# A change to a kernel

A Trainium2 kernel in raw Bass. Each change is traced through the code before it is run; then its result is given, and at the end why.

## The inputs

The reference program's inputs, by name, type and shape:

~~~text
x: float32 [3125, 96]
src: int32 [103125]
dst: int32 [103125]
edge_attr_32: float32 [103125, 32]
L0_gnn_W: float32 [3, 96, 96]
L0_gnn_att_src: float32 [3, 4, 24]
L0_gnn_att_dst: float32 [3, 4, 24]
L0_gnn_bias: float32 [3, 96]
L1_gnn_W1: float32 [96, 96]
L1_gnn_b1: float32 [96]
L1_gnn_W2: float32 [96, 96]
L1_gnn_b2: float32 [96]
L1_gnn_gamma: float32 [96]
L1_gnn_beta: float32 [96]
L1_gnn_eps: float32 [1]
L2_gnn_qW: float32 [96, 96]
L2_gnn_kW: float32 [96, 96]
L2_gnn_vW: float32 [96, 96]
L3_gnn_We: float32 [32, 96]
L3_gnn_be: float32 [96]
L3_gnn_W1: float32 [96, 96]
L3_gnn_b1: float32 [96]
L3_gnn_W2: float32 [96, 96]
L3_gnn_b2: float32 [96]
L3_gnn_gamma: float32 [96]
L3_gnn_beta: float32 [96]
~~~

## The kernel

This version passes the check below. Parts that the changes do not touch are left out, as marked.

~~~python
import math
import concourse.bass as bass
from concourse import mybir
from contextlib import ExitStack, nullcontext
N, D, E, ED, HEADS, LAYERS = 3125, 96, 103125, 32, 4, 3
DH = D // HEADS
P = 128
NT = -(-N // P)
NP = NT * P
NFULL = N // P
NREST = N - NFULL * P
ET = -(-E // P)
EREST = E - (P - 1) * ET
G = 13
NG = ET // G
BT = 5
NB = NT // BT
BW = BT * P
HW = BW // 2
VW = 32
# ... lines 21 to 28 left out
RANK_T = 2 * RANK_BANK
TB = 16
GROUP_ROWS = TB * P
SORTED_TILES = -(-(ET + BINS) // TB) * TB
SORTED_GROUPS = SORTED_TILES // TB
RW = ED + 2
LONE = 6
T_CHUNKS = -(-ET // P)
# ... lines 37 to 45 stand in the diff
LN_EPS = BN_EPS = 1e-5
SLOPE = 0.2
BIG = 1e30
f32, bf16, i32, u16 = mybir.dt.float32, mybir.dt.bfloat16, mybir.dt.int32, mybir.dt.uint16
ALU = mybir.AluOpType
ACT = mybir.ActivationFunctionType
AX = mybir.AxisListType
def bcast_rows(ap, n):
    return ap.unsqueeze(0).to_broadcast([n, ap.shape[0]])
# ... lines 55 to 72 left out
def program(nc, a, out):
    ctx = ExitStack()
    with ctx:
        sb = lambda n, s, d=f32: ctx.enter_context(nc.sbuf_tensor(n, s, d))
# ... lines 77 to 80 left out
        edges = {"slot": nc.dram_tensor("edge_slot", [P, ET], i32), "ends": nc.dram_tensor("edge_ends", [P, ET, 2], f32),
                 "column": nc.dram_tensor("tile_column", [T_CHUNKS * P, 1], i32), "need": nc.dram_tensor("tile_need", [T_CHUNKS * P, 1], i32),
                 "early": nc.dram_tensor("early_rows", [EARLY_GROUPS * P, TB * D], f32),
# ... lines 84 to 129 left out
def begin(nc, a, x, ident, wext, arow, counts, edges, project):
    ctx = ExitStack()
    with ctx:
        ctx.enter_context(nc.cleanup_on_exit())
        sb = lambda n, s, d=f32: ctx.enter_context(nc.sbuf_tensor("pl" + n, s, d))
        sem = lambda n: nc.alloc_semaphore("st" + n)
# ... lines 136 to 140 left out
        earlier = sb("earlier", [P, P])
        before, ones, ident_b = (sb(n, [P, P], bf16) for n in ("before", "ones", "ident_b"))
# ... lines 143 to 147 left out
        same = sb("same", [P, G, P], bf16)
# ... lines 149 to 176 left out
        with nc.Block() as block:
            @block.sync
            def _(sp):
# ... lines 180 to 182 left out
                sp.dma_start(x[0:NREST, NFULL, :], a["x"][NFULL * P:N, :]).then_inc(loaded, 16)
                sp.wait_ge(padded, 2)
                for ap, t in ((a["src"], src_i), (a["dst"], dst_i)):
                    for lo, hi in ((0, 112), (112, P - 1)):
                        sp.dma_start(t[lo:hi, :], ap[lo * ET:hi * ET].rearrange("(p t) -> p t", t=ET)).then_inc(loaded, 16)
                    sp.dma_start(t[P - 1:P, 0:EREST], ap[(P - 1) * ET:E].rearrange("(p t) -> p t", p=1)).then_inc(loaded, 16)
                sp.wait_ge(zeros_set, 1)
                for part, done in zip(counts, zeroed):
# ... lines 191 to 193 left out
                    sp.dma_start(part[NP * NP:NP * NP + P, :], zeros[:, 0:1]).then_inc(done, 16)
# ... lines 195 to 221 left out
            def _(dve):
# ... lines 223 to 231 left out
                nc.vector.memset(unused_row[:, :, ED:ED + 1], -1.0).then_inc(row_made, 1)
# ... lines 233 to 242 left out
            def _(pool):
                for t in range(ET):
# ... lines 245 to 252 left out
                    nc.gpsimd.indirect_dma_start(counts[w][:, :], bass.IndirectOffsetOnAxis(ap=cell_slot[:, g % 2, j:j + 1], axis=0),
                                                 cell_add[:, g % 2, j:j + 1], None, compute_op=ALU.add).then_inc(added[w], 16)
# ... lines 255 to 307 left out
            def _(dve):
# ... lines 309 to 314 left out
                nc.vector.scalar_tensor_tensor(cell[:], cell[:], float(NP), slot_f[:], ALU.mult, ALU.add).then_inc(cells_made, 1)
# ... lines 316 to 321 left out
                def count(g):
# ... lines 323 to 325 left out
                    nc.vector.tensor_tensor(same[:], rows[:, 0:G * P].rearrange("p (t c) -> p t c", c=P),
                                            key.unsqueeze(2).to_broadcast([P, G, P]), ALU.is_equal).then_inc(rows_free, 1)
# ... lines 328 to 354 left out
                def members(out, t, m, done):
                    return nc.vector.tensor_tensor(out, bin_f[:, t:t + m].unsqueeze(2).to_broadcast([P, m, BINS]), bin_ps.unsqueeze(1).to_broadcast([P, m, BINS]),
                                                   ALU.is_equal).then_inc(done, 1)
# ... lines 358 to 367 left out
                def keep_histogram():
                    dve.wait_ge(counted, T_CHUNKS)
                    part = ET - (T_CHUNKS - 1) * P
# ... lines 371 to 428 left out
def transpose_and_project(nc, tag, cur, ident, xT, project=None, outer=None, entry=None):
    ctx = ExitStack()
    with ctx:
        if outer is None:
            ctx.enter_context(nc.cleanup_on_exit())
        sb = lambda n, s, d=f32: ctx.enter_context(nc.sbuf_tensor(tag + n, s, d))
        sem = lambda n: nc.alloc_semaphore(tag + n)
# ... lines 436 to 481 left out
def gat_project(nc, a, layer, cur, ident, xT, hx, wext, arow, att, outer=None, entry=None):
    WE = D + 2 * HEADS
    def project(ctx, block, sem, sb):
# ... lines 485 to 490 left out
        def start(dve):
# ... lines 492 to 494 left out
            for k in range(2):
                step(nc.vector.tensor_tensor(prod[:, k, :], wext[:, 0:D], arow[:, k, :], ALU.mult))
                nc.vector.reduce_sum(wext[:, D + k * HEADS:D + (k + 1) * HEADS], prod[:, k, :].rearrange("p (h c) -> p h c", c=DH),
                                     axis=AX.X).then_inc(weights_made, 1)
# ... lines 499 to 506 left out
def make_tables(nc, a, ident, halves_rows, log_counts, edges):
    ctx = ExitStack()
    with ctx:
        ctx.enter_context(nc.cleanup_on_exit())
        sb = lambda n, s, d=f32: ctx.enter_context(nc.sbuf_tensor("mt" + n, s, d))
        sem = lambda n: nc.alloc_semaphore("mt" + n)
# ... lines 513 to 582 left out
def source_rows(nc, tag, xT, wext, src_row, outer=None, projected=None):
    ctx = ExitStack()
    with ctx:
        if outer is None:
            ctx.enter_context(nc.cleanup_on_exit())
        sem = lambda n: nc.alloc_semaphore(tag + n)
        ps = ctx.enter_context(nc.psum_tensor(tag + "ps", [P, 4, 512], f32))
        row_ready, row_kept = sem("row_ready"), sem("row_kept")
        chunks = [(h, c, min(512, NP - c)) for h in range(HEADS) for c in range(0, NP, 512)]
# ... lines 592 to 606 left out
def edge_scatter(nc, ctx, a, edges, tag, first, last):
    sb = lambda n, s, d=f32: ctx.enter_context(nc.sbuf_tensor(tag + n, s, d))
    sem = lambda n: nc.alloc_semaphore(tag + n)
# ... lines 610 to 655 left out
def gat_attend(nc, a, layer, ident, hx, att, src_row, log_counts, y, edges, wext, arow):
    ctx = ExitStack()
    tag = f"ga{layer}"
    with ctx:
        ctx.enter_context(nc.cleanup_on_exit())
        sb = lambda n, s, d=f32: ctx.enter_context(nc.sbuf_tensor(tag + n, s, d))
        sem = lambda n: nc.alloc_semaphore(tag + n)
# ... lines 663 to 667 left out
        RUN_TILES = (9, 8, 8)
        RUN_FIRST = (0, 9, 17)
        RW_MAX = RUN_TILES[0] * P
        FOUR = P // VW
# ... lines 672 to 674 left out
        M_BUFS = 4
        E_BUFS = 3
        AHEAD = 2
        L_BUFS = AHEAD + 1
# ... lines 679 to 725 left out
        bias = sb("bias", [P, D])
# ... lines 727 to 749 left out
        o_kept, o_turned, out_steps = (sem(n) for n in ("o_kept", "o_turned", "out_steps"))
# ... lines 751 to 774 left out
        with nc.Block() as block:
            @block.sync
            def _(sp):
                if project:
                    load_gat_weights(sp, a, layer, wext, arow, w_loaded)
                sp.dma_start(bias[:], bcast_rows(a["L0_gnn_bias"][layer], P)).then_inc(bias_loaded, 16)
                for _, _, load in loads:
# ... lines 782 to 785 left out
                    else:
# ... lines 787 to 789 left out
                        row, first, width = (block_first[j] + q) * P, RUN_FIRST[c] * P, RUN_TILES[c] * P
                        sp.dma_start(mask[:, k, 0:width], log_counts[row:row + P, first:first + width]).then_inc(mask_loaded[k], 16)
            @block.gpsimd
            def _(pool):
                scattering = scatter(pool)
                def add_masks(r):
                    j, c, h = runs[r]
                    first, width = RUN_FIRST[c] * P, RUN_TILES[c] * P
                    for i, q in enumerate(added_tiles(j)):
                        row = (block_first[j] + q) * P
                        pool.wait_ge(clamped, add_count[r] + i + 1)
                        pool.dma_start(logit[:, r % L_BUFS, q, 0:width], log_counts[row:row + P, first:first + width], accum_op=ALU.add).then_inc(mask_added[r % L_BUFS], 16)
# ... lines 802 to 813 left out
            def _(dve):
                nc.vector.reduce_sum(fold[:], ident[:].rearrange("p (e c) -> p c e", c=VW), axis=AX.X).then_inc(fold_made, 1)
                if project:
                    dve.wait_ge(w_loaded, 48)
                    for k in range(2):
                        nc.vector.tensor_tensor(prod[:, k, :], wext[:, 0:D], arow[:, k, :], ALU.mult).then_inc(prod_made, 1)
                    for k in range(2):
                        dve.wait_ge(prod_made, k + 1)
                        nc.vector.reduce_sum(wext[:, D + k * HEADS:D + (k + 1) * HEADS], prod[:, k, :].rearrange("p (h c) -> p h c", c=DH),
                                             axis=AX.X).then_inc(weights_made, 1)
                def node_terms():
# ... lines 825 to 828 left out
                    nc.vector.tensor_scalar(dst_less[:], att[:, :, HEADS:2 * HEADS], -1.0 / (1.0 - SLOPE), None, ALU.add).then_inc(setup, 1)
                    dve.wait_ge(setup, 1)
                def maximum(n):
# ... lines 832 to 839 left out
                    nc.vector.tensor_tensor_reduce(out=unused[:], in0=near[:, f, :], in1=src_row[:, h, f * HALF:(f + 1) * HALF], scale=1.0, scalar=LOWEST,
                                                   op0=ALU.add, op1=ALU.max, accum_out=top[:, q, h, f:f + 1]).then_inc(max_done, 1)
# ... lines 842 to 851 left out
                def clamp(r, q):
# ... lines 853 to 856 left out
                    nc.vector.tensor_scalar(logit[:, r % L_BUFS, q, 0:width], src_row[:, h, first:first + width], dst_bias[:, j % 2, q, h:h + 1],
                                            low_bias[:, j % 2, q, h:h + 1], ALU.add, ALU.max).then_inc(clamped, 1)
                def finish_logit(r, q):
# ... lines 860 to 862 left out
                    part = logit[:, r % L_BUFS, q, 0:width]
                    nc.vector.scalar_tensor_tensor(part, src_row[:, h, first:first + width], least[:, block_first[j] + q, h:h + 1], part, ALU.max, ALU.add).then_inc(logit_ready, 1)
# ... lines 865 to 907 left out
            def _(act):
                if project:
                    for n, (t, k) in enumerate(turn_groups):
                        act.wait_ge(x_turned, n + 1)
                        nc.scalar.activation(xT[:, t * P:(t + k) * P], psE[0:D, n % E_BUFS, 0:k * P], ACT.Copy).then_inc(x_kept, 1)
                    for n, (h, c) in enumerate(row_chunks):
                        act.wait_ge(row_ready, n + 1)
                        nc.scalar.activation(src_row[:, h, c:c + RC], psO[:, n % HEADS, 0:RC], ACT.Copy, scale=1.0 - SLOPE).then_inc(row_kept, 1)
                    for n, (t, k) in enumerate(turn_groups):
# ... lines 917 to 920 left out
                        nc.scalar.activation(att[:, t:t + k, :], ps[:, :, D:WE], ACT.Copy).then_inc(kept, 1)
                act.wait_ge(setup, 1)
                def add_bias(r, q):
# ... lines 924 to 930 left out
                    nc.scalar.activation(logit[:, r % L_BUFS, q, 0:width], mask[:, k, 0:width], ACT.Identity, bias=dst_bias[:, j % 2, q, h:h + 1]).then_inc(act_biased, 1)
                def keep_output(r):
# ... lines 933 to 936 left out
                    nc.scalar.activation(o_sb[:, h, 0:width], psO[:, h, 0:width], ACT.Copy).then_inc(o_kept, 1)
# ... lines 938 to 940 left out
                for u, (r, t) in enumerate(units):
# ... lines 942 to 950 left out
                    nc.scalar.activation(prob[:, u % P_BUFS, 0:width], psE[:, u % E_BUFS, 0:width], ACT.Exp, bias=src_fifth[:, tile(r, t), h:h + 1]).then_inc(exp_ready, 1)
# ... lines 952 to 955 left out
            def _(pe):
                if project:
# ... lines 958 to 965 left out
                    for n, (h, c) in enumerate(row_chunks):
                        if n >= HEADS:
                            pe.wait_ge(row_kept, n - HEADS + 1)
                        nc.tensor.matmul(psO[:, n % HEADS, 0:RC], wext[:, D + h:D + h + 1].to_broadcast([D, P]), xT[:, c:c + RC], start=True, stop=True).then_inc(row_ready, 1)
# ... lines 970 to 978 left out
                def turn_output(j):
                    pe.wait_ge(o_kept, HEADS * (j + 1))
# ... lines 981 to 985 left out
                def values(v):
# ... lines 987 to 992 left out
                    if c == 0 and t == FOUR - 1 and j:
                        pe.wait_ge(o_kept, HEADS * (j - 1) + h + 1)
                    for w in range(v - t % FOUR, v + 1):
                        s = units[w][1]
                        row = (s % FOUR) * VW
# ... lines 998 to 1018 left out
def layer_norm(nc, tag, x, y):
    ctx = ExitStack()
    with ctx:
        ctx.enter_context(nc.cleanup_on_exit())
        sb = lambda n, s, d=f32: ctx.enter_context(nc.sbuf_tensor(tag + n, s, d))
        sem = lambda n: nc.alloc_semaphore(tag + n)
        mean, var = sb("mean", [P, NT]), sb("var", [P, NT])
        steps, var_ready, std_ready = (sem(n) for n in ("steps", "var_ready", "std_ready"))
        with nc.Block() as block:
            @block.vector
            def _(dve):
# ... lines 1030 to 1037 left out
                nc.vector.tensor_scalar(var[:], var[:], 1.0 / D, LN_EPS, ALU.mult, ALU.add).then_inc(var_ready, 1)
                dve.wait_ge(std_ready, 1)
                step(nc.vector.reciprocal(var[:], var[:]))
                step(nc.vector.tensor_tensor(x[:], x[:], over(var), ALU.mult))
            @block.scalar
            def _(act):
                act.wait_ge(var_ready, 1)
                nc.scalar.activation(var[:], var[:], ACT.Sqrt).then_inc(std_ready, 1)
def gin_pool(nc, a, x, xT, halves_rows):
    ctx = ExitStack()
    with ctx:
        ctx.enter_context(nc.cleanup_on_exit())
        sb = lambda n, s, d=f32: ctx.enter_context(nc.sbuf_tensor("gin" + n, s, d))
        sem = lambda n: nc.alloc_semaphore("gin" + n)
# ... lines 1052 to 1058 left out
        pieces = [(j, k) for j in range(NB) for k in range(NB)]
        with nc.Block() as block:
            @block.sync
            def _(sp):
                sp.dma_start(eps[:], bcast_rows(a["L1_gnn_eps"], D)).then_inc(eps_loaded, 16)
                for n, (j, k) in enumerate(pieces):
                    if n >= RING:
                        sp.wait_ge(summed, n - RING + 1)
                    for w, part in enumerate(halves_rows):
                        sp.dma_start(half[:, n % RING, w], part[k * BW:(k + 1) * BW, j * BW:(j + 1) * BW].rearrange("(t p) c -> p t c", p=P)).then_inc(loaded[n % RING], 16)
# ... lines 1069 to 1080 left out
            def _(dve):
                def add_parts(n):
# ... lines 1083 to 1085 left out
                    nc.vector.tensor_tensor(cnt[:, n % RING], half[:, n % RING, 0], half[:, n % RING, 1], ALU.add).then_inc(summed, 1)
                def keep(j):
                    dve.wait_ge(used, NB * (j + 1))
                    block_T = xT[:, j * BW:(j + 1) * BW].rearrange("p (f c) -> p f c", f=2)
                    nc.vector.scalar_tensor_tensor(block_T, block_T, eps[:, 0:1], ps[:, j % 2, :, 0:HW], ALU.mult, ALU.add).then_inc(kept, 1)
                dve.wait_ge(eps_loaded, 16)
                nc.vector.tensor_scalar(eps[:], eps[:], 1.0, None, ALU.add).then_inc(eps_made, 1)
# ... lines 1093 to 1096 left out
                        keep(j - 1)
                keep(NB - 1)
def mlp_norm(nc, a, layer, ident, xT, y):
    ctx = ExitStack()
    with ctx:
        ctx.enter_context(nc.cleanup_on_exit())
        sb = lambda n, s, d=f32: ctx.enter_context(nc.sbuf_tensor(layer + n, s, d))
        sem = lambda n: nc.alloc_semaphore(layer + n)
# ... lines 1105 to 1111 stand in the diff
        multiplied = [sem(f"multiplied{k}") for k in range(2)]
        acted = [sem(f"acted{k}") for k in range(2)]
        normed = sem("normed")
        chunks = [(c, min(512, NP - c)) for c in range(0, NP, 512)]
        groups = [(t, min(4, NT - t)) for t in range(0, NT, 4)]
        with nc.Block() as block:
            @block.sync
            def _(sp):
                for k in range(2):
                    sp.dma_start(w[:, k, :], a[f"{layer}_W{k + 1}"]).then_inc(loaded, 16)
                for k, name in enumerate(("b1", "b2", "gamma", "beta")):
                    sp.dma_start(vec[:, k:k + 1], a[f"{layer}_{name}"].unsqueeze(1)).then_inc(loaded, 16)
            @block.tensor
            def _(pe):
                pe.wait_ge(loaded, 96)
                for k, src in ((0, xT), (1, z1)):
                    for n, (c, m) in enumerate(chunks):
                        if k == 1:
                            pe.wait_ge(acted[0], n + 1)
# ... lines 1131 to 1138 stand in the diff
                        last = nc.tensor.transpose(psY[:, n % 2, j * D:(j + 1) * D], z1[:, (t + j) * P:(t + j + 1) * P], ident[0:D, 0:D])
                    last.then_inc(turned, 1)
            @block.scalar
            def _(act):
                act.wait_ge(loaded, 96)
                for k, dst, func in ((0, z1, ACT.Relu), (1, z2, ACT.Identity)):
                    for n, (c, m) in enumerate(chunks):
                        act.wait_ge(multiplied[k], n + 1)
                        nc.scalar.activation(dst[:, c:c + m], ps[k][:, n % 2, 0:m], func, bias=vec[:, k:k + 1]).then_inc(acted[k], 1)
# ... lines 1148 to 1167 stand in the diff
def value_project(nc, a, x, ident, xT, hx):
    def project(ctx, block, sem, sb):
        wv = sb("wv", [D, D])
        w_loaded, steps = sem("w_loaded"), sem("steps")
        @block.sync
        def _(sp):
            sp.dma_start(wv[:], a["L2_gnn_vW"]).then_inc(w_loaded, 16)
        def start(dve):
# ... lines 1176 to 1184 left out
def project_heads(nc, a, xT, heads_T):
    ctx = ExitStack()
    with ctx:
        ctx.enter_context(nc.cleanup_on_exit())
        sb = lambda n, s, d=f32: ctx.enter_context(nc.sbuf_tensor("ph" + n, s, d))
        sem = lambda n: nc.alloc_semaphore("ph" + n)
# ... lines 1191 to 1194 left out
        with nc.Block() as block:
# ... lines 1196 to 1208 left out
            def _(act):
                for n, (w, c, m) in enumerate(jobs):
                    if w == 0:
                        act.wait_ge(projected, n + 1)
                        nc.scalar.activation(heads_T["k"][:, c:c + m], ps[:, n % 4, 0:m], ACT.Copy).then_inc(kept_k, 1)
# ... lines 1214 to 1220 left out
def dot_and_messages(nc, a, x, ident, xT, hx, log_counts, y, xtab, edges):
    value_project(nc, a, x, ident, xT, hx)
    ctx = ExitStack()
    with ctx:
        sb = lambda n, s, d=f32: ctx.enter_context(nc.sbuf_tensor("dot" + n, s, d))
# ... lines 1226 to 1228 left out
        sem = lambda n: nc.alloc_semaphore("dot" + n)
# ... lines 1230 to 1239 left out
        banks = ctx.enter_context(nc.psum_tensor("dotbanks", [P, 8, 512], f32))
# ... lines 1241 to 1245 left out
        o_kept, o_turned, out_steps = (sem(n) for n in ("o_kept", "o_turned", "out_steps"))
        TILES = NB * NT
# ... lines 1248 to 1254 left out
        turns_of.append(("output", NB - 1))
# ... lines 1256 to 1271 left out
        norm_steps, var_ready, std_ready, xe_made, filled, x_stored = (sem(n) for n in ("norm_steps", "var_ready", "std_ready", "xe_made", "filled", "x_stored"))
        norm_parts = (slice(0, FIRST), slice(FIRST, NT))
        esb = lambda n, s, d=f32: ctx.enter_context(nc.sbuf_tensor("em" + n, s, d))
        esem = lambda n: nc.alloc_semaphore("em" + n)
        ROWS = 5
        XG = 4
        E_BUFS = W_BUFS
        M_BUFS = 3
        CT = 4
        NCH = TB // CT
        BANKS = NT // BANK_BLOCKS
        chunks_in = lambda g: (min((g + 1) * TB, USED_TILES) - g * TB) // CT
        visits = [0, 1]
        for e in range(2, EARLY_GROUPS):
            visits += [EARLY_GROUPS + 2 * (e - 2), EARLY_GROUPS + 2 * (e - 2) + 1, e]
        visits += range(EARLY_GROUPS + 2 * (EARLY_GROUPS - 2), SORTED_GROUPS)
        assert sorted(visits) == list(range(SORTED_GROUPS))
        chunks = [(i, g, c) for i, g in enumerate(visits) for c in range(chunks_in(g))]
        CHUNKS = len(chunks)
# ... lines 1291 to 1294 left out
        src_uses = lambda k: len(range(k, SORTED_GROUPS, ROWS))
        be = esb("be", [P, D])
        we = esb("we", [P, CT, D])
        zero = esb("zero", [P, 512], bf16)
        local_id = esb("local_id", [P, P])
        column = esb("column", [1, SORTED_TILES], i32)
        need = esb("need", [1, EARLY_GROUPS * TB], i32)
        row = esb("row", [P, ROWS, TB, RW])
        src = esb("src", [P, SORTED_GROUPS, TB], i32)
        feat = esb("feat", [P, 2, TB, ED])
        featT = esb("featT", [P, 2, NCH, P])
        xg = esb("xg", [P, XG, TB, D])
        msg = esb("msg", [P, M_BUFS, CT, D])
        same = esb("same", [P, M_BUFS, CT, P])
        early_in = work[:, :, :, :].rearrange("p k h c -> p k (h c)")[:, :, 0:TB * D].rearrange("p k (t d) -> p k t d", d=D)
# ... lines 1310 to 1318 stand in the diff
        early_loaded = [esem(f"early_loaded{k}") for k in range(E_BUFS)]
        src_made, feat_packed, feat_turned, feat_kept, pre_ready, raw_ready, msg_ready, same_ready, summed = (
            esem(n) for n in ("src_made", "feat_packed", "feat_turned", "feat_kept", "pre_ready", "raw_ready", "msg_ready", "same_ready", "summed"))
        sorted_groups = edges["sorted"][:, :].rearrange("(g p k) w -> g p (k w)", p=P, k=TB)
        scatter, _ = edge_scatter(nc, ctx, a, edges, "dots", *DOT_GROUPS)
        visit_row = lambda i: (row_loaded[i % ROWS], 16 * (src_uses(i % ROWS) + i // ROWS + 1))
        with nc.Block() as block:
            @block.sync
            def _(sp):
                sp.dma_start(be[:], bcast_rows(a["L3_gnn_be"], P)).then_inc(be_loaded, 16)
                sp.dma_start(column[:], edges["column"][0:SORTED_TILES, :].rearrange("t o -> o t")).then_inc(column_loaded, 16)
                sp.dma_start(need[:], edges["need"][0:EARLY_GROUPS * TB, :].rearrange("t o -> o t")).then_inc(need_loaded, 16)
                sp.wait_ge(we_cleared, 1)
                for k in range(CT):
                    sp.dma_start(we[k * ED:(k + 1) * ED, k, :], a["L3_gnn_We"]).then_inc(we_loaded, 16)
                sp.wait_ge(scattering, 1)
                for g in range(SORTED_GROUPS):
                    if g >= ROWS:
                        sp.wait_ge(src_made, g - ROWS + 1)
                    sp.dma_start(row[:, g % ROWS, :, :].rearrange("p k w -> p (k w)"), sorted_groups[g]).then_inc(row_loaded[g % ROWS], 16)
                def load_row(i):
                    sp.dma_start(row[:, i % ROWS, :, :].rearrange("p k w -> p (k w)"), sorted_groups[visits[i]]).then_inc(row_loaded[i % ROWS], 16)
                sp.wait_ge(src_made, SORTED_GROUPS)
                for i in range(ROWS):
                    load_row(i)
                sp.dma_start(xtab[FIRST * P:NP, :].rearrange("(t p) d -> p t d", p=P), x[:, FIRST:NT, :]).then_inc(filled, 16)
                sp.wait_ge(xe_made, 1)
                sp.wait_ge(filled, 16)
                sp.dma_start(xtab[0:FIRST * P, :].rearrange("(t p) d -> p t d", p=P), y[:, 0:FIRST, :]).then_inc(x_stored, 16)
                def load_early(g):
                    if g < E_BUFS:
                        sp.wait_ge(prob_used, TILES)
                    else:
                        sp.wait_ge(raw_ready, visit_end[visit_of[g - E_BUFS] + 1])
# ... lines 1353 to 1359 stand in the diff
                        sp.wait_ge(gathered[g % XG][c], 16 * CT * (g // XG + 1))
                    sp.dma_start(edges["early"][g * P:(g + 1) * P, :], xg[:, g % XG, :, :].rearrange("p k d -> p (k d)")).then_inc(early_stored[g % XG], 16)
                for i, g in enumerate(visits):
                    if i >= ROWS:
                        sp.wait_ge(same_ready, visit_end[i - ROWS + 1])
                        sp.wait_ge(feat_packed, i - ROWS + 1)
                        load_row(i)
                    if 2 <= g < EARLY_GROUPS:
                        load_early(g)
            @block.gpsimd
            def _(pool):
                nc.gpsimd.iota(local_id[:], pattern=[[1, P]], base=0, channel_multiplier=0, allow_small_or_imprecise_dtypes=True).then_inc(id_made, 1)
                for _ in scatter(pool):
                    pass
                pool.sem_inc(scattering, 1)
                for g in range(SORTED_GROUPS):
                    pool.wait_ge(row_loaded[g % ROWS], 16 * (g // ROWS + 1))
                    nc.gpsimd.tensor_copy(src[:, g, :], row[:, g % ROWS, :, ED + 1]).then_inc(src_made, 1)
                pool.wait_ge(src_made, SORTED_GROUPS)
                pool.wait_ge(need_loaded, 16)
                for g in range(SORTED_GROUPS):
                    h = g % XG
                    if g < EARLY_GROUPS:
                        held(pool, need_met, x_stored, pool.value_load(need[0:1, g * TB + TB - 1:(g + 1) * TB], min_val=16, max_val=32))
                    elif g == EARLY_GROUPS:
                        pool.wait_ge(x_stored, 32)
                    before = g - XG
                    if 0 <= before < EARLY_GROUPS:
                        pool.wait_ge(early_stored[h], 16 * (before // XG + 1))
                    for c in range(chunks_in(g)):
                        if before >= EARLY_GROUPS:
                            pool.wait_ge(raw_ready, visit_end[visit_of[before]] + c + 1)
                        for t in range(c * CT, (c + 1) * CT):
                            nc.gpsimd.indirect_dma_start(xg[:, h, t, :], None, xtab[:, :],
                                                         bass.IndirectOffsetOnAxis(ap=src[:, g, t:t + 1], axis=0)).then_inc(gathered[h][c], 16)
            @block.tensor
            def _(pe):
# ... lines 1397 to 1416 left out
                def turn_output(j):
                    pe.wait_ge(o_kept, j + 1)
# ... lines 1419 to 1432 left out
                pe.wait_ge(out_steps, OUT * NB)
                pe.wait_ge(zero_made, 1)
                for k in range(BANKS):
                    nc.tensor.matmul(ps_a[:, k, :], zero[:, 0:P], zero[:], start=True, stop=False, skip_group_check=True)
                pe.wait_ge(column_loaded, 16)
                pe.wait_ge(we_loaded, 16 * CT)
# ... lines 1439 to 1446 left out
                def project(v):
# ... lines 1448 to 1452 left out
                    nc.tensor.matmul(ps_m[:, v % 2, 0:CT * D], featT[:, i % 2, c, :], we[:].rearrange("p t d -> p (t d)"),
                                     start=True, stop=True).then_inc(pre_ready, 1)
                def add_up(v):
                    i, g, c = chunks[v]
                    if c == 0:
                        pe.reg_load(at, column[0:1, g * TB:(g + 1) * TB])
                    pe.wait_ge(same_ready, v + 1)
                    pe.wait_ge(msg_ready, v + 1)
                    for t in range(CT):
                        lo = pe.snap(at[c * CT + t], min_val=0, max_val=(BANKS - 1) * 512 + (BANK_BLOCKS - 1) * D)
                        last = nc.tensor.matmul(flat_a[:, bass.ds(lo, D)], same[:, v % M_BUFS, t, :], msg[:, v % M_BUFS, t, :],
                                                start=False, stop=(v == CHUNKS - 1 and t == CT - 1), skip_group_check=True)
# ... lines 1465 to 1467 left out
                for v, (i, g, c) in enumerate(chunks):
# ... lines 1469 to 1474 left out
            def _(act):
# ... lines 1476 to 1482 left out
                def keep_output(j):
                    act.wait_ge(prob_used, (j + 1) * NT)
                    nc.scalar.activation(o_sb[:].rearrange("p (f c) -> p f c", f=2), psO[:, :, 0:HW], ACT.Copy).then_inc(o_kept, 1)
                def deviation(n):
                    act.wait_ge(var_ready, n + 1)
# ... lines 1488 to 1491 left out
                for t in range(TILES):
# ... lines 1493 to 1496 left out
                    nc.scalar.activation(cnt[:, t % C_BUFS, :], logs[:, n % RING, t % BT, :], ACT.Exp, bias=less_one[:, 0:1]).then_inc(cnt_made, 1)
                    if t >= W_BUFS:
                        act.wait_ge(prob_used, t - W_BUFS + 1)
                    for f in range(2):
                        for g in range(2):
# ... lines 1502 to 1504 left out
                            if (f, g) == (0, 0):
                                nc.scalar.activation(w, psS[:, n % S_BUFS, :, 0:HW], ACT.Relu, bias=ten[:, 0:1], scale=-1.0).then_inc(exp_ready, 1)
                            else:
                                nc.scalar.activation(w, psS[:, n % S_BUFS, :, 0:HW], ACT.Exp).then_inc(exp_ready, 1)
                            if (f, g) == (0, 1):
                                act.wait_ge(exp_ready, score_count["score", t, 0, 0])
                                w = work[:, t % W_BUFS, 0:2, 0:HW]
                                nc.scalar.activation(w, w, ACT.Exp, bias=ten[:, 0:1], scale=-1.0).then_inc(capped, 1)
                        if t >= NT and t % NT == OUT_AFTER and f == 0:
                            keep_output(t // NT - 1)
                    if t % BT == BT - 1 and t // BT + RING < NB * BT:
                        load_logs(t // BT + RING)
# ... lines 1517 to 1522 stand in the diff
                    if i >= 2:
                        act.wait_ge(feat_turned, i - 1)
                    nc.scalar.activation(feat[:, i % 2, :, :], row[:, i % ROWS, :, 0:ED], ACT.Copy).then_inc(feat_packed, 1)
                def keep(i):
                    k = chunks_in(visits[i])
                    act.wait_ge(feat_turned, i + 1)
                    if i >= 2:
                        act.wait_ge(pre_ready, visit_end[i - 1])
                    nc.scalar.activation(featT[:, i % 2, 0:k, :], ps_f[:, 0:k, :], ACT.Copy).then_inc(feat_kept, 1)
# ... lines 1532 to 1537 left out
                for v, (i, g, c) in enumerate(chunks):
# ... lines 1539 to 1544 left out
                    nc.scalar.activation(msg[:, v % M_BUFS, :, :], msg[:, v % M_BUFS, :, :], ACT.Relu).then_inc(msg_ready, 1)
            @block.vector
            def _(dve):
                norm_step = Chain(dve, norm_steps)
                def over(t, part):
                    return t[:, part].unsqueeze(2).to_broadcast([P, part.stop - part.start, D])
                def norm_begin(part):
                    xs, ys = x[:, part, :], y[:, part, :]
                    norm_step(nc.vector.tensor_tensor(xs, xs, ys, ALU.add))
                    norm_step(nc.vector.reduce_sum(mean[:, part], xs, axis=AX.X))
                    norm_step(nc.vector.tensor_scalar(mean[:, part], mean[:, part], 1.0 / D, None, ALU.mult))
                    norm_step(nc.vector.tensor_tensor(xs, xs, over(mean, part), ALU.subtract))
                    norm_step(nc.vector.tensor_tensor(ys, xs, xs, ALU.mult))
                    norm_step(nc.vector.reduce_sum(var[:, part], ys, axis=AX.X))
                    nc.vector.tensor_scalar(var[:, part], var[:, part], 1.0 / D, LN_EPS, ALU.mult, ALU.add).then_inc(var_ready, 1)
                def norm_end(n):
                    part = norm_parts[n]
                    xs, ys = x[:, part, :], y[:, part, :]
                    dve.wait_ge(std_ready, n + 1)
                    norm_step(nc.vector.reciprocal(var[:, part], var[:, part]))
                    norm_step(nc.vector.tensor_tensor(xs, xs, over(var, part), ALU.mult))
                    nc.vector.tensor_tensor(ys, xs, be[:].unsqueeze(1).to_broadcast([P, part.stop - part.start, D]), ALU.add).then_inc(xe_made, 1)
                def output(j):
# ... lines 1568 to 1571 left out
                    step(nc.vector.tensor_scalar(rden[:], o[:, :, :, DH], 1e-8, None, ALU.add))
                    step(nc.vector.reciprocal(rden[:], rden[:]))
                    for h in range(HEADS):
                        last = nc.vector.tensor_tensor(yb[:, :, h * DH:(h + 1) * DH], o[:, :, h, 0:DH],
                                                       rden[:, :, h:h + 1].to_broadcast([P, BT, DH]), ALU.mult)
                    step(last)
                    step(nc.vector.tensor_tensor(yb, yb, x[:, j * BT:(j + 1) * BT, :], ALU.add))
                nc.vector.memset(less_one[:], -1.0).then_inc(one_made, 1)
                nc.vector.memset(ten[:], 10.0).then_inc(one_made, 1)
                nc.vector.memset(we[:], 0.0).then_inc(we_cleared, 1)
                nc.vector.memset(zero[:], 0.0).then_inc(zero_made, 1)
                for t in range(TILES):
                    dve.wait_ge(cnt_made, t + 1)
                    for f in range(2):
                        part = 2 * t + f
                        cols = slice(f * HW, (f + 1) * HW)
                        dve.wait_ge(exp_ready, 2 * part + 2)
                        first = 0 if f else 2
                        w = work[:, t % W_BUFS, first:HEADS, cols]
                        times = lambda heads: cnt[:, t % C_BUFS, cols].unsqueeze(1).to_broadcast([P, heads, HW])
                        nc.vector.tensor_scalar(w, w, EXP_LOW, None, ALU.max).then_inc(clipped, 1)
                        if f == 0:
                            dve.wait_ge(capped, t + 1)
                            low = work[:, t % W_BUFS, 0:2, cols]
                            nc.vector.scalar_tensor_tensor(low, low, EXP_LOW, times(2), ALU.max, ALU.mult).then_inc(prob_ready, 1)
                        dve.wait_ge(clipped, part + 1)
                        nc.vector.scalar_tensor_tensor(w, w, EXP_HIGH, times(HEADS - first), ALU.min, ALU.mult).then_inc(prob_ready, 1)
# ... lines 1599 to 1602 left out
                    if t == (FIRST_BLOCK + 1) * NT + OUT_AFTER + 3:
                        dve.wait_ge(be_loaded, 16)
                        norm_end(0)
                output(NB - 1)
                dve.wait_ge(filled, 16)
                norm_begin(norm_parts[1])
                norm_end(1)
                def one_hot(v):
                    i, g, c = chunks[v]
                    lo = c * CT
                    if c == 0:
# ... lines 1614 to 1622 stand in the diff
                    lo = c * CT
                    dve.wait_ge(pre_ready, v + 1)
                    if g < EARLY_GROUPS:
                        dve.wait_ge(early_loaded[g % E_BUFS], 16 * (g // E_BUFS + 1))
                        rows_of = early_in[:, g % E_BUFS, lo:lo + CT, :]
                    else:
                        dve.wait_ge(gathered[g % XG][c], 16 * CT * (g // XG + 1))
                        rows_of = xg[:, g % XG, lo:lo + CT, :]
                    nc.vector.tensor_tensor(msg[:, v % M_BUFS, :, :].rearrange("p t d -> p (t d)"), ps_m[:, v % 2, 0:CT * D],
                                            rows_of.rearrange("p t d -> p (t d)"), ALU.add).then_inc(raw_ready, 1)
# ... lines 1633 to 1635 left out
                for k in range(BANKS):
                    lo = k * BANK_BLOCKS
                    nc.vector.tensor_tensor(y[:, lo:lo + BANK_BLOCKS, :].rearrange("p t d -> p (t d)"), ps_a[:, k, 0:BANK_BLOCKS * D],
                                            x[:, lo:lo + BANK_BLOCKS, :].rearrange("p t d -> p (t d)"), ALU.add)
def store(nc, x, out):
    with nc.semaphore("stored") as stored, nc.Block() as block:
        @block.sync
        def _(sp):
            sp.dma_start(out[0:NFULL * P, :].rearrange("(t p) d -> p t d", p=P), x[:, 0:NFULL, :]).then_inc(stored, 16)
            sp.dma_start(out[NFULL * P:N, :], x[0:NREST, NFULL, :]).then_inc(stored, 16)
# ... lines 1646 to 1650 left out
def kernel(**inputs):
# ... lines 1652 to 1661 left out
    out = nc.dram_tensor("out_dram", (N, D), _mybir.dt.float32, kind="ExternalOutput").ap()
# ... lines 1663 to 1665 left out
~~~

## The check

Each version is built for the chip and then run in the instruction-level simulator with its race detector on. The run must end, and the outputs must be finite and agree with the reference within bounds. A version can fail by a data race, a semaphore race, a deadlock, NaN or inf, wrong values, a read of memory that it has not written, or a refusal by the build. The simulator fills memory that was never written with NaN and refuses most reads of bytes that still belong to an earlier tile.

## Change 1, to the kernel above

~~~diff
--- before.py
+++ after.py
@@ -37,9 +37,9 @@
 BANK_BLOCKS = 5
 USED_TILES = -(-((ET * P + BINS * (P - 1)) // P) // 4) * 4
 EARLY_GROUPS = 16
-TABLE_GROUPS = (0, 8)
-LAYER_GROUPS = ((8, 22), (22, 36), (36, 50))
-DOT_GROUPS = (50, 62)
+TABLE_GROUPS = (0, 6)
+LAYER_GROUPS = ((6, 22), (22, 38), (38, 55))
+DOT_GROUPS = (55, 62)
 MEMBERS_AT, BASES_AT, RANKS_AT = 2, 11, 14
 HI_BITS = 9
 ZF = 5000
@@ -1105,7 +1105,8 @@
         w = sb("w", [D, 2, D])
         vec = sb("vec", [D, 4])
         z1, z2 = sb("z1", [D, NP]), sb("z2", [D, NP])
-        stat = sb("stat", [D, 4])
+        stat = sb("stat", [D, 5])
+        part = sb("part", [D, -(-N // 512), 6])
         ps = [ctx.enter_context(nc.psum_tensor(f"{layer}ps{k}", [D, 2, 512], f32)) for k in range(2)]
         psY = ctx.enter_context(nc.psum_tensor(layer + "psY", [P, 2, 512], f32))
         loaded, steps, var_ready, std_ready, scaled, turned, kept = (sem(n) for n in ("loaded", "steps", "var_ready", "std_ready", "scaled", "turned", "kept"))
@@ -1131,8 +1132,8 @@
                         if n >= 2:
                             pe.wait_ge(acted[k], n - 1)
                         nc.tensor.matmul(ps[k][:, n % 2, 0:m], w[:, k, :], src[:, c:c + m], start=True, stop=True).then_inc(multiplied[k], 1)
-                pe.wait_ge(normed, 1)
                 for n, (t, k) in enumerate(groups):
+                    pe.wait_ge(normed, n + 1)
                     if n >= 2:
                         pe.wait_ge(kept, n - 1)
                     for j in range(k):
@@ -1148,20 +1149,22 @@
                 act.wait_ge(var_ready, 1)
                 nc.scalar.activation(stat[:, 2:3], stat[:, 1:2], ACT.Sqrt).then_inc(std_ready, 1)
                 act.wait_ge(scaled, 1)
-                nc.scalar.activation(z1[:], z2[:], ACT.Relu, bias=vec[:, 3:4], scale=stat[:, 3:4]).then_inc(normed, 1)
+                for c, m in chunks:
+                    nc.scalar.activation(z1[:, c:c + m], z2[:, c:c + m], ACT.Relu, bias=stat[:, 4:5], scale=stat[:, 3:4]).then_inc(normed, 1)
             @block.vector
             def _(dve):
                 step = Chain(dve, steps)
-                dve.wait_ge(acted[1], len(chunks))
-                step(nc.vector.reduce_sum(stat[:, 0:1], z2[:, 0:N], axis=AX.X))
-                step(nc.vector.tensor_scalar(stat[:, 0:1], stat[:, 0:1], 1.0 / N, None, ALU.mult))
-                step(nc.vector.tensor_scalar(z2[:], z2[:], stat[:, 0:1], None, ALU.subtract))
-                step(nc.vector.tensor_tensor(z1[:, 0:N], z2[:, 0:N], z2[:, 0:N], ALU.mult))
-                step(nc.vector.reduce_sum(stat[:, 1:2], z1[:, 0:N], axis=AX.X))
-                nc.vector.tensor_scalar(stat[:, 1:2], stat[:, 1:2], 1.0 / N, BN_EPS, ALU.mult, ALU.add).then_inc(var_ready, 1)
+                for n, (c, m) in enumerate(chunks):
+                    dve.wait_ge(acted[1], n + 1)
+                    last = nc.vector.bn_stats(part[:, n, :], z2[:, c:min(c + m, N)])
+                step(last)
+                step(nc.vector.bn_aggr(stat[:, 0:2], part[:].rearrange("d n k -> d (n k)")))
+                nc.vector.tensor_scalar(stat[:, 1:2], stat[:, 1:2], BN_EPS, None, ALU.add).then_inc(var_ready, 1)
                 dve.wait_ge(std_ready, 1)
                 step(nc.vector.reciprocal(stat[:, 2:3], stat[:, 2:3]))
-                nc.vector.tensor_tensor(stat[:, 3:4], stat[:, 2:3], vec[:, 2:3], ALU.mult).then_inc(scaled, 1)
+                step(nc.vector.tensor_tensor(stat[:, 3:4], stat[:, 2:3], vec[:, 2:3], ALU.mult))
+                step(nc.vector.tensor_tensor(stat[:, 0:1], stat[:, 0:1], stat[:, 3:4], ALU.mult))
+                nc.vector.tensor_tensor(stat[:, 4:5], vec[:, 3:4], stat[:, 0:1], ALU.subtract).then_inc(scaled, 1)
                 for n, (t, k) in enumerate(groups):
                     dve.wait_ge(turned, n + 1)
                     nc.vector.tensor_copy(y[:, t:t + k, :].rearrange("p t d -> p (t d)"), psY[:, n % 2, 0:k * D]).then_inc(kept, 1)
@@ -1310,9 +1313,10 @@
         ps_a = banks[:, 0:BANKS, :]
         ps_f = banks[:, BANKS, :].rearrange("p (c q) -> p c q", q=P)
         ps_m = banks[:, BANKS + 1:BANKS + 3, :]
+        id_ps = banks[:, BANKS + 1, CT * D:CT * D + P]
         flat_a = ps_a.rearrange("p k c -> p (k c)")
-        be_loaded, we_cleared, we_loaded, column_loaded, need_loaded, need_met, scattering, zero_made, id_made = (
-            esem(n) for n in ("be_loaded", "we_cleared", "we_loaded", "column_loaded", "need_loaded", "need_met", "scattering", "zero_made", "id_made"))
+        be_loaded, we_cleared, we_loaded, column_loaded, need_loaded, need_met, scattering, zero_made, id_made, id_placed = (
+            esem(n) for n in ("be_loaded", "we_cleared", "we_loaded", "column_loaded", "need_loaded", "need_met", "scattering", "zero_made", "id_made", "id_placed"))
         row_loaded = [esem(f"row_loaded{k}") for k in range(ROWS)]
         gathered = [[esem(f"gathered{h}_{c}") for c in range(NCH)] for h in range(XG)]
         early_stored = [esem(f"early_stored{k}") for k in range(XG)]
@@ -1353,7 +1357,7 @@
                     sp.wait_ge(early_stored[g % XG], 16 * (g // XG + 1))
                     sp.dma_start(early_in[:, g % E_BUFS].rearrange("p k d -> p (k d)"), edges["early"][g * P:(g + 1) * P, :]).then_inc(early_loaded[g % E_BUFS], 16)
                 for g in range(EARLY_GROUPS):
-                    if g == EARLY_GROUPS - 3:
+                    if g == EARLY_GROUPS // 2 + 1:
                         load_early(0)
                         load_early(1)
                     for c in range(NCH):
@@ -1517,6 +1521,9 @@
                     if t == (FIRST_BLOCK + 1) * NT + OUT_AFTER + 2:
                         deviation(0)
                 keep_output(NB - 1)
+                act.wait_ge(id_made, 1)
+                act.wait_ge(o_kept, NB)
+                nc.scalar.activation(id_ps, local_id[:], ACT.Copy).then_inc(id_placed, 1)
                 deviation(1)
                 def pack(i):
                     act.wait_ge(*visit_row(i))
@@ -1614,9 +1621,9 @@
                         dve.wait_ge(*visit_row(i))
                     if v >= M_BUFS:
                         dve.wait_ge(summed, v - M_BUFS + 1)
-                    nc.vector.scalar_tensor_tensor(same[:, v % M_BUFS, :, :], local_id[:].unsqueeze(1).to_broadcast([P, CT, P]), 0.0,
-                                                   row[:, i % ROWS, lo:lo + CT, ED:ED + 1].to_broadcast([P, CT, P]), ALU.add, ALU.is_equal).then_inc(same_ready, 1)
-                dve.wait_ge(id_made, 1)
+                    nc.vector.tensor_tensor(same[:, v % M_BUFS, :, :], id_ps.unsqueeze(1).to_broadcast([P, CT, P]),
+                                            row[:, i % ROWS, lo:lo + CT, ED:ED + 1].to_broadcast([P, CT, P]), ALU.is_equal).then_inc(same_ready, 1)
+                dve.wait_ge(id_placed, 1)
                 one_hot(0)
                 one_hot(1)
                 for v, (i, g, c) in enumerate(chunks):
~~~

### Trace

1. The hunks, in order.
- Constants: `TABLE_GROUPS`, `LAYER_GROUPS` and `DOT_GROUPS` re-cut the ranges given to `edge_scatter`.
- `mlp_norm` buffers: `stat` grows to [96, 5]; new `part` [96, 7, 6].
- `mlp_norm` TensorE: the `normed` wait moves into the group loop as `n + 1`.
- `mlp_norm` ScalarE and VectorE: Relu per chunk with bias `stat[:, 4:5]`; `bn_stats` and `bn_aggr` replace the two-pass mean and variance; `z2` is no longer centred.
- New PSUM view `id_ps` in bank `BANKS + 1`; new semaphore `id_placed`.
- Sync queue: `load_early(0)` and `load_early(1)` are issued at g = 9 instead of 13.
- ScalarE copies `local_id` into `id_ps` after `keep_output(NB - 1)`.
- `one_hot` becomes a `tensor_tensor` reading `id_ps`, gated by `id_placed`.

2. Ranges. ET = 806, G = 13, NG = 62. The new ranges 0-6, 6-22, 22-38, 38-55, 55-62 cover 0..62 with no gap or overlap. The body of `edge_scatter` (610-655) and the lines of `gat_attend` that pace it are left out.

3. `mlp_norm` shapes. NP = 3200, so `chunks` has 7 entries: c = 0, 512, ..., 3072, the last 128 wide. `part` has ceil(3125/512) = 7 rows, which matches. `bn_stats` reads 512 columns for n = 0..5 and columns 3072:3125, 53 of them, for n = 6. Each waits `acted[1] >= n + 1`, which the Identity activation writing that chunk of `z2` raises. `step(last)` stands between the last `bn_stats` and `bn_aggr`; `Chain` itself is left out. All seven rows are written before the read of 42 values. How `bn_aggr` weights six chunks of 512 against one of 53, the Trainium skill does not say, so this value question stays open.

4. `mlp_norm` arithmetic. `stat[:, 1:2]` = var + eps, then Sqrt to column 2, reciprocal, times gamma to column 3 (scale). Column 0 becomes mean times scale, column 4 = beta minus that. Relu(z2·scale + beta − mean·scale) equals the old Relu((z2 − mean)·scale + beta). Column 4 is written by the instruction that raises `scaled`, and `act.wait_ge(scaled, 1)` precedes its first read.

5. `normed`. `groups` is t = 0, 4, ..., 24 with k = 4 and a last k = 1. Group 0 reads `z1` columns 0:512, group 3 reads 1536:2048, group 6 reads 3072:3200: the same spans as chunks 0, 3 and 6. `normed` counts 1..7 from ScalarE alone, and group n waits n + 1. Can the Relu overwrite `z1` while the k = 1 matmuls still read it? It follows `act.wait_ge(multiplied[1], 7)` on the same queue, raised by the last of those matmuls, so no. The removed VectorE use of `z1` as scratch took the wait `dve.wait_ge(acted[1], len(chunks))` with it, and n = 6 restores that value.

6. Early loads. At g = 9 the sync queue waits `prob_used >= TILES`, then `early_stored[0] >= 16` and `early_stored[1] >= 16`. Stores of g = 0, 4, 8 raise `early_stored[0]`; g = 1, 5 raise `early_stored[1]`. Can 16 be met by a mix of stores 0 and 4? Store 4 waits `gathered[0][c]` for group 4, whose gathers GpSimd issues only after `pool.wait_ge(early_stored[h], 16 * (before // XG + 1))` = 16. Store 0 is therefore complete alone at 16; store 1 likewise. Deadlock? `prob_used` reaching TILES comes from the attention matmuls, and the printed attention loops wait on nothing that stores 9..15 raise. The stores are delayed, not blocked.

7. Geometry of `id_ps`. BANKS = 25 // 5 = 5. `ps_a` is banks 0-4, `ps_f` bank 5, `ps_m` banks 6 and 7. `id_ps` is bank 6, columns 384:512. `project(v)` writes `ps_m[:, v % 2, 0:CT * D]`, columns 0:384 of bank 6 for even v, on all 128 partitions. The bytes are disjoint, the bank and quadrants are shared. The `start=True` matmul clears bits, not data, so the ids survive. Operands are legal: an fp32 ScalarE write to PSUM, and a `tensor_tensor` with one PSUM input (`row` is SBUF).

8. The ScalarE write. It waits `id_made` and `o_kept >= NB`, so `local_id` is written and the last `psO` read is done. TensorE's `turn_output(NB - 1)` waits the same `o_kept` value and starts at the same moment. Which banks `psS` and `psO` use is in lines 1241-1245, left out, and where the turned output goes is left out too. Readers wait `id_placed >= 1`, one increment, before `one_hot(0)`.

9. Do VectorE reads of `id_ps` meet TensorE writes of bank 6? The Trainium skill, "PSUM — Partial Sum Buffer", states that a TensorE write and a VectorE read in one bank and quadrant collide even at disjoint columns, and that guarding goes by bank.
- First trip: VectorE runs `norm_end(1)`, waits `id_placed`, then `one_hot(0)` and `one_hot(1)`, both reading bank 6. Their waits are `visit_row(0)` only; `summed` applies from v = 3. The wait `pre_ready >= 1` comes after both.
- TensorE waits `out_steps`, `zero_made`, `column_loaded`, `we_loaded`, then reaches `project(0)`, which writes bank 6.
- VectorE has not yet waited on `pre_ready`, so the matmul is not ordered before these reads. For the reverse order TensorE needs `same_ready`. Its printed wait on `same_ready` is in `add_up(v)`, which also needs `msg_ready >= v + 1`, which comes from `raw_ready` and so from `pre_ready`, that is from `project(v)`. `add_up(0)` thus follows `project(0)` and cannot guard it.
- The waits inside `project` (1448-1452) are left out. The diff leaves them unchanged, and before it `one_hot` touched no PSUM.

10. Later trips. The calls of `one_hot` for v ≥ 2 lie in lines 1633-1635, left out. Every call reads bank 6 whatever the parity of v, while TensorE alternates banks 6 and 7 so that it writes one as VectorE reads the other. `one_hot(v)` waits `summed >= v - 2`, which orders it after `add_up(v - 3)` and after the projects issued before that, not against the next even `project`. For the last chunks the picture is the same until the final even v. No added line makes TensorE wait on `same_ready` before writing bank 6.

11. Weighing. Steps 2 and 4-6 close on printed lines, apart from the unseen scatter pacing. The `bn_aggr` weighting in step 3 could give wrong values, but that shows only at the output comparison, after the run. The bank-6 pair in step 9, `one_hot(0)` and `one_hot(1)` against `project(0)`, has no printed order in either direction and recurs in step 10. The ScalarE write of step 8 is a possible earlier conflict of the same kind. The forecast is a data race in PSUM bank 6; a pass would need the unseen waits in `project` to keep the engines apart on every even chunk.

Verdict before the run: it fails with a data race (chance of passing: 33 in 100).

### Result

The version failed with a data race.

~~~text
PsumBankConflict: PSUM bank conflict (core 0): PE WRITE(dotbanks) and the earlier DVE READ(dotbanks) both use PSUM bank 6, partitions 0-31, and nothing orders them: the earlier instruction is DVE instruction #4000 and engine PE is only synchronized with DVE instructions through #3998.
Prior Instruction I-58719 : DVE TensorTensor out=[dt.float32@emsame_set+512:[[1536, 128], [1, 512]]] in=[dt.float32@dotbanks_set+3456:[[4096, 128], [0, 4], [1, 128]], dt.float32@emrow_set+168:[[2720, 128], [34, 4], [0, 128]]] op=AluOpType.is_equal  update:S[emsame_ready]++1
Current Instruction I-47403 :  PE Matmult wait:S[emfeat_kept]>=1 out=[dt.float32@dotbanks_set+3072:[[4096, 128], [1, 384]]] in=[dt.float32@emwe_set:[[384, 128], [1, 384]], dt.float32@emfeatT_set:[[1024, 128], [1, 128]]] start_tensor_calc=True stop_tensor_calc=True tile_size=(128, 128) tile_position=(0, 0)  update:S[empre_ready]++1
~~~

## Trying a fix

Step 9 found this: DVE #4000 is `one_hot(1)` (`same` offset 512), the matmul is `project(0)`, and PE knows DVE only through #3998. The fix guards step 10's recurrence in both directions: even projects wait on `same_ready`, odd `one_hot` calls on `pre_ready`. No bank is free.

~~~diff
--- before.py
+++ after.py
@@ -1455,4 +1455,6 @@
                     if v >= 2:
                         pe.wait_ge(raw_ready, v - 1)
+                    if v % 2 == 0:
+                        pe.wait_ge(same_ready, max(v + 1, 2))
                     nc.tensor.matmul(ps_m[:, v % 2, 0:CT * D], featT[:, i % 2, c, :], we[:].rearrange("p t d -> p (t d)"),
                                      start=True, stop=True).then_inc(pre_ready, 1)
@@ -1622,4 +1624,6 @@
                     if v >= M_BUFS:
                         dve.wait_ge(summed, v - M_BUFS + 1)
+                    if v >= 3 and v % 2 == 1:
+                        dve.wait_ge(pre_ready, v)
                     nc.vector.tensor_tensor(same[:, v % M_BUFS, :, :], id_ps.unsqueeze(1).to_broadcast([P, CT, P]),
                                             row[:, i % ROWS, lo:lo + CT, ED:ED + 1].to_broadcast([P, CT, P]), ALU.is_equal).then_inc(same_ready, 1)
~~~

Each even project now follows `one_hot(v)`, and `project(0)` follows both initial calls; each later odd `one_hot(v)` follows `project(v - 1)`. The likely call `one_hot(v + 2)` after each raw sum leaves no cycle, provided TensorE runs `add_up(v - 3)` before `project(v)`. A longer unseen lead would deadlock. The `bn_aggr` weighting and the ids' survival beside `start=True` are still untested by the comparison. A pass is more likely than not. Chance of passing: 73 in 100.

The patched version passed the check.

The pass confirms that the two waits cure the conflict on the simulated run; the patched version was not run on a chip. `id_ps` stays in bank 6. Given up is the overlap of each even `project(v)` with `one_hot(v)`, of `project(0)` with `one_hot(1)`, and of odd `one_hot(v)`, from v = 3, with `project(v - 1)`. The call `one_hot(v + 2)` and TensorE's lead were guesses at left-out lines; neither wait was tested alone.

## Why change 1 failed

The deciding rule comes from the Trainium skill, "PSUM — Partial Sum Buffer": two engines that access one bank and quadrant at the same time collide even at disjoint columns. A run on a chip would meet the fault whenever the two overlap in time: that page reports error status 1004 and mostly wrong data for colliding readers (not run here). Before the change `one_hot` read `local_id` and `row` in SBUF, and the chunk loop's read of `ps_m` followed `dve.wait_ge(pre_ready, v + 1)`.

The trace in hindsight. Step 9 decided it, with the geometry of step 7. Step 9 rested on the left-out waits of `project`; the message settles that they do not cover `one_hot(1)`. Step 10 rested on left-out calls, and the failing run stopped before later trips. The ScalarE write doubted in step 8 was not reported, and it stands unchanged in the patched version, which passed. That version also keeps `bn_stats` and `bn_aggr`, the new ranges, the earlier `load_early` calls and the ids beside the `start=True` matmul, which closes the doubts left open in steps 2, 3 and 8 for the simulator check only.

To carry over. When a change makes one engine use a PSUM bank that another engine also uses, as with a constant parked in spare columns, check each access, reads included, against each of the other engine's accesses to that bank and quadrant for an ordering wait; disjoint columns do not separate them.
